# A change to a kernel

A Trainium2 kernel in raw Bass. Each change is traced through the code before it is run; then its result is given, and at the end why.

## The inputs

From the reference program:

~~~python
kernel_name = 'mk_gnn_preln_d4_gnn_r32_5a6da7'
~~~

The reference program's inputs, by name, type and shape:

~~~text
x: float32 [50000, 128]
src: int32 [25000]
dst: int32 [25000]
edge_attr_4: float32 [25000, 4]
L0_gnn_a_i: float32 [128]
L0_gnn_a_j: float32 [128]
L0_gnn_W: float32 [128, 128]
L1_gnn_agg_W: float32 [128, 128]
L1_gnn_agg_b: float32 [128]
L1_gnn_edge_W1: float32 [4, 128]
L1_gnn_edge_b1: float32 [128]
L1_gnn_edge_W2: float32 [128, 1]
L1_gnn_edge_b2: float32 [1]
L1_gnn_upd_W1: float32 [256, 128]
L1_gnn_upd_b1: float32 [128]
L1_gnn_upd_W2: float32 [128, 128]
L1_gnn_upd_b2: float32 [128]
L1_gnn_ln_g: float32 [128]
L1_gnn_ln_b: float32 [128]
L1_gnn_res_W: float32 [128, 128]
L2_gnn_W: float32 [128, 128]
L3_gnn_eps: float32 [1]
L3_gnn_W1: float32 [128, 256]
L3_gnn_b1: float32 [256]
L3_gnn_W2: float32 [256, 128]
L3_gnn_b2: float32 [128]
~~~

## The kernel

This version passes the check below. Parts that the changes do not touch are left out, as marked.

~~~python
from contextlib import ExitStack, contextmanager
import concourse.bass as bass
from concourse import mybir
F32 = mybir.dt.float32
BF16 = mybir.dt.bfloat16
I32 = mybir.dt.int32
ALU = mybir.AluOpType
ACT = mybir.ActivationFunctionType
N = 50000
E = 25000
D = 128
P = 128
ET = -(-E // P)
EP = ET * P
K = 4
EG = ET // K
GC = P * K
PN = P
GN = PN * K
NG = -(-N // GN)
NPAD = NG * GN
# ... lines 22 to 27 stand in the diff
NOWHERE = N + DUMP
LAST = N - (NG - 1) * GN
DW = D + 4
def ds(start, size):
    return bass.ds(start, size)
class Steps:
    def __init__(self, eng, sem, base, passed, between=()):
        self.eng, self.sem, self.value, self.passed, self.between = eng, sem, base, passed, list(between)
    def __call__(self, ins):
        ins.then_inc(self.sem, 1)
        self.value = self.value + 1
        if self.between:
            self.between.pop(0)()
        self.eng.wait_ge(self.sem, self.value)
    def rest(self):
        for emit in self.between:
            emit()
# ... lines 45 to 47 left out
    def __init__(self, t_, name, n, rows=P):
# ... lines 49 to 54 left out
def roots(dve, step, s, last, lo, hi):
    step(last)
    dve.sem_inc(step.passed, 1)
    v, a, y = (x[:, lo:hi] for x in (s.v, s.a, s.y))
    dve.tensor_scalar(s.nmr[:, lo:hi], s.st[:, lo:hi, 1], -1.0, None, ALU.mult)
# ... lines 60 to 70 left out
def over(eng, n, unroll, ahead, body):
    loops = (n - ahead) // unroll
    for g in range(unroll):
        body(g, g, 0)
    with eng.Fori(1, loops) as i:
        for b in range(unroll):
            body(unroll * i + b, b, i)
    for g in range(unroll * loops, n):
        body(g, g % unroll, g // unroll)
def wait(eng, s, value):
    if not isinstance(value, int) or value > 0:
        eng.wait_ge(s, value)
def there(g, n):
    return not isinstance(g, int) or 0 <= g < n
def program(nc, a, out):
    with ExitStack() as whole:
        bank = [whole.enter_context(nc.psum_tensor(f"bank{i}", [128, 512], F32)) for i in range(8)]
        def sb(name, shape, dt=F32, ctx=whole):
            return ctx.enter_context(nc.sbuf_tensor(name, shape, dt))
        def dram(name, rows, width=D):
            return nc.dram_tensor(name, (rows, width), F32, kind="Internal").ap()
        agg0 = dram("agg0", N + DUMP + 1)
# ... lines 93 to 99 left out
        ident = sb("ident", [128, 128])
        src_t = sb("src_t", [P, ET], I32)
        end_t = sb("end_t", [P, ET], I32)
        where_t = sb("where_t", [P, ET], I32)
        with semaphores(nc, whole) as sem:
            with ExitStack() as ctx:
                esb = lambda name, shape, dt=F32: sb(name, shape, dt, ctx)
                prepare(nc, a, sem, sb, bank, ident, src_t, end_t)
                m_dst = esb("m_dst", [P, ET * D])
                si = esb("si", [P, ET])
                sj = esb("sj", [P, ET])
                alpha = esb("alpha", [P, ET])
                src_p = esb("src_p", [P, ET], I32)
                dst_p = esb("dst_p", [P, ET], I32)
                src_k = esb("src_k", [P, ET], I32)
# ... lines 115 to 122 stand in the diff
        with semaphores(nc, whole) as sem:
            layer1_edges(nc, a, sem, sb, bank, ident, agg0, xs, x1, agg1, wrow, src_t, end_t, gates)
            layer1_nodes(nc, a, sem, sb, bank, ident, x1, agg1, x2)
        with semaphores(nc, whole, last=True) as sem:
            layer2(nc, a, sem, sb, bank, ident, x2, xe, out, src_t, where_t, gates)
            layer3(nc, a, sem, sb, bank, ident, table, xe, share, out, where_t, end_t, gates)
@contextmanager
def semaphores(nc, whole, last=False):
    with ExitStack() as ctx:
# ... lines 132 to 134 left out
            if name not in mine:
                mine[name] = (whole if pool else ctx).enter_context(nc.semaphore(name))
            return mine[name]
# ... lines 138 to 144 stand in the diff
            @block.sync
            def _(sp):
                clear(sp, 0)
# ... lines 148 to 158 left out
                clear(pe, 4)
def prepare(nc, a, sem, sb, bank, ident, src_t, end_t):
    with ExitStack() as ctx:
# ... lines 162 to 168 stand in the diff
                sp.dma_start(nxt_i[:, :], a["nxt_t"]).then_inc(loaded, 16)
                sp.dma_start(src_t[:, :], a["src_t"]).then_inc(loaded, 16)
            @block.gpsimd
            def _(pool):
                pool.memset(ident[:, :], 0.0).then_inc(made, 1)
                pool.wait_ge(made, 1)
                pool.affine_select(out=ident[:, :], in_=ident[:, :], compare_op=ALU.not_equal, fill=1.0,
                                   base=0, pattern=[[-1, 128]], channel_multiplier=1).then_inc(made, 1)
            @block.vector
            def _(dve):
                step = Steps(dve, step_s, 0, None)
                dve.wait_ge(loaded, 48)
                dve.tensor_copy(key[:, :], dst_i[:, :])
                step(dve.tensor_copy(nxt[:, :], nxt_i[:, :]))
                step(dve.tensor_tensor(isend[:, :], key[:, :], nxt[:, :], ALU.not_equal))
                step(dve.scalar_tensor_tensor(tmp[:, :], key[:, :], float(SKIP), isend[:, :], ALU.subtract, ALU.mult))
                step(dve.tensor_scalar(end_t[:, :], tmp[:, :], float(SKIP), None, ALU.add))
def edge_rows(nc, a, sem, sb, bank, ident, agg0, agg1, xs, m_dst, si, sj, src_p, dst_p, src_k, dst_k, ew_t):
    with ExitStack() as ctx:
        t_ = lambda name, shape, dt=F32: sb("a_" + name, shape, dt, ctx)
        zeros = t_("zeros", [PN, FILL * DW])
        R = 4
# ... lines 191 to 194 left out
        cur = [t_(f"cur{b}", [P, 2 * K], I32) for b in range(R)]
        ln = [Stats(t_, f"ln{b}", 2 * K) for b in range(2)]
        junk = t_("junk", [P, 2 * K, D])
# ... lines 198 to 210 left out
        stashed = [sem(f"a_stashed{b}") for b in range(R)]
        staged, stats, relued, dots, copied, step_s, hid_mm, hid_done, ew_mm = (
            sem("a_" + s) for s in ("staged", "stats", "relued", "dots", "copied", "step", "hid_mm", "hid_done", "ew_mm"))
# ... lines 214 to 220 stand in the diff
                sp.dma_start(src_p[:, :], a["src"].rearrange("(p t) -> p t", t=ET)).then_inc(consts, 16)
                sp.dma_start(dst_p[:, :], a["dst"].rearrange("(p t) -> p t", t=ET)).then_inc(consts, 16)
                sp.dma_start(src_k[:, :], a["src_k"].rearrange("(p t) -> p t", t=ET)).then_inc(consts, 16)
                sp.dma_start(dst_k[:, :], a["dst_k"].rearrange("(p t) -> p t", t=ET)).then_inc(consts, 16)
                sp.dma_start(ai[:, :], row("L0_gnn_a_i").broadcast_to([P, D])).then_inc(consts, 16)
                sp.dma_start(aj[:, :], row("L0_gnn_a_j").broadcast_to([P, D])).then_inc(consts, 16)
# ... lines 227 to 229 left out
                sp.dma_start(b2[:, :], row("L1_gnn_edge_b2").broadcast_to([P, 1])).then_inc(consts, 16)
                sp.dma_start(w0[:, :], a["L0_gnn_W"]).then_inc(consts, 16)
                sp.wait_ge(zeroed, 1)
                for r in range(0, (N + DUMP - NPAD) // REST, FILL):
                    n = min(FILL, (N + DUMP - NPAD) // REST - r)
                    sp.dma_start(agg0[NPAD + r * REST:NPAD + (r + n) * REST, :].rearrange("(p r) d -> p (r d)", r=n), zeros[0:REST, 0:n * D]).then_inc(filled, 16)
                def stash(j, b, i):
                    sp.wait_ge(gathered[b], 128 * (i + 1))
                    sp.dma_start(xs.rearrange("(p t) d -> p t d", t=ET)[:, ds(j * K, K), :], xg[b][:, K:2 * K, :]).then_inc(stashed[b], 16)
                def supply(j, b, i):
                    wait(sp, hid_mm, j - 1)
                    sp.dma_start(at[b % 2][:, :], a["attr"][:, ds(j * GC, GC)]).then_inc(attr[b % 2], 16)
                    for agg, width in ((agg0, D), (agg1, DW)):
                        sp.dma_start(agg[ds(j * P * FILL, P * FILL), :].rearrange("(p r) d -> p (r d)", r=FILL), zeros[:, 0:FILL * width]).then_inc(filled, 16)
                    if there(j - 1, EG):
                        stash(j - 1, (b - 1) % R, i if b else i - 1)
                over(sp, EG, R, 1, supply)
# ... lines 247 to 251 left out
            def _(pool):
                pool.memset(zeros[:, :], 0.0).then_inc(zeroed, 1)
                pool.wait_ge(consts, 176)
                def gather(j, b, i):
                    wait(pool, relued, 2 * K * (j - R + 1))
                    pool.sem_inc(passed, 1)
                    wait(pool, stashed[b], 16 * i)
                    pool.sem_inc(passed, 1)
                    pool.wait_ge(staged, 2 * j + 2)
                    pool.sem_inc(passed, 1)
# ... lines 262 to 267 left out
            def _(dve):
                dve.wait_ge(consts, 176)
                def dot(j, c):
                    def one(k, o, h, v):
                        ins = dve.scalar_tensor_tensor(junk[:, o + k, :], h, 1.0, v[:, :], ALU.mult, ALU.mult,
                                                       accum_out=sc[c][:, o + k:o + k + 1])
# ... lines 274 to 276 left out
                def stage(j, b):
                    dve.tensor_copy(cur[b][:, 0:K], dst_p[:, ds(j * K, K)]).then_inc(staged, 1)
                    dve.tensor_copy(cur[b][:, K:2 * K], src_p[:, ds(j * K, K)]).then_inc(staged, 1)
# ... lines 280 to 290 left out
                def group(j, b, i):
# ... lines 292 to 301 left out
                    dve.tensor_copy(sj[:, ds(j * K, K)], sc[c][:, K:2 * K]).then_inc(copied, 1)
                for b in range(R):
                    stage(b, b)
                dve.tensor_tensor(wi[:, :], w0[:, :], ident[:, :], ALU.add).then_inc(made_w, 1)
# ... lines 306 to 309 left out
            def _(act):
                act.wait_ge(consts, 176)
                def relu(j, b, i):
# ... lines 313 to 323 left out
                    act.activation(ht[c][:, :], bank[3][:, 0:GC], ACT.Copy).then_inc(evac, 1)
                    if there(j - 1, EG):
                        keep(j - 1, 1 - c)
                def keep(j, c):
                    act.wait_ge(prod, j + 1)
                    act.activation(m_dst[:, ds(j * K * D, K * D)], bank[4 + c][0:P, 0:K * D], ACT.Copy).then_inc(kept, 1)
# ... lines 330 to 334 left out
            def _(pe):
# ... lines 336 to 351 left out
                def weigh(j, b, i):
                    turn(j, b)
                    pe.wait_ge(hid_done, j + 1)
                    for k in range(K):
                        last = pe.matmul(bank[2][0:P, ds(j * K + k, 1)], hid[b][:, k * P:(k + 1) * P], w2[:, :],
# ... lines 357 to 364 left out
                over(pe, EG, 2, 2, weigh)
def softmax(nc, sem, sb, bank, ident, si, sj, dst_p, alpha, earlier, spare, share):
    with ExitStack() as ctx:
        t_ = lambda name, shape: sb("s_" + name, shape, F32, ctx)
        key, e, same, gate, f, f2, bk, w = (t_(n, [P, ET]) for n in ("key", "e", "same", "gate", "f", "f2", "bk", "w"))
        gate_b = t_("gate_b", [P, ET])
        cols = t_("cols", [P, 1])
        row = {n: t_("row_" + n, [1, 128]) for n in
               ("k0", "kl", "cont", "on", "g_on", "g_cont", "onb", "g_onb", "g_contb", "edge", "run", "enter", "rev")}
        step_s, rows_s, cols_s, e1, e2, made, shares, kept = (
# ... lines 375 to 381 stand in the diff
                sp.dma_start(share.rearrange("(p t) -> p t", t=ET), f[:, :]).then_inc(kept, 16)
# ... lines 383 to 395 stand in the diff
                step = Steps(dve, step_s, 0, None)
                def to_row(dst_row, col):
                    step(dve.tensor_copy(cols[:, :], col))
                    dve.sem_inc(rows_s, 1)
# ... lines 400 to 402 left out
                def to_col(src_row):
                    dve.sem_inc(rows_s, 1)
# ... lines 405 to 408 left out
                step(dve.tensor_copy(key[:, :], dst_p[:, :]))
                step(dve.tensor_tensor(f[:, :], si[:, :], sj[:, :], ALU.add))
                step(dve.scalar_tensor_tensor(e[:, :], f[:, :], 0.01, f[:, :], ALU.mult, ALU.max))
                dve.memset(same[:, :], 1.0)
                step(dve.tensor_tensor(gate_b[:, 1:ET], key[:, 1:ET], key[:, 0:ET - 1], ALU.is_equal))
                step(dve.tensor_copy(same[:, 1:ET], gate_b[:, 1:ET]))
                step(dve.tensor_scalar(gate[:, :], same[:, :], 1.0, BIG, ALU.subtract, ALU.mult))
                step(dve.memset(gate_b[:, :], 0.0))
                step(dve.tensor_copy(gate_b[:, 0:ET - 1], gate[:, 1:ET]))
                to_row(row["k0"], key[:, 0:1])
                to_row(row["kl"], key[:, ET - 1:ET])
                step(dve.memset(r["cont"], 0.0))
                step(dve.tensor_tensor(row["cont"][0:1, 1:P], row["k0"][0:1, 1:P], row["kl"][0:1, 0:P - 1], ALU.is_equal))
                step(dve.tensor_tensor(r["edge"], r["k0"], r["kl"], ALU.is_equal))
                step(dve.tensor_tensor(r["on"], r["edge"], r["cont"], ALU.mult))
                step(dve.tensor_scalar(r["g_on"], r["on"], 1.0, BIG, ALU.subtract, ALU.mult))
                step(dve.tensor_scalar(r["g_cont"], r["cont"], 1.0, BIG, ALU.subtract, ALU.mult))
# ... lines 426 to 446 left out
                dve.tensor_tensor(f[:, :], e[:, :], bk[:, :], ALU.subtract).then_inc(e1, 1)
                dve.wait_ge(e2, 1)
                def one_over_total(x):
                    step(dve.tensor_tensor_scan(f[:, :], same[:, :], x[:, :], 0.0, ALU.mult, ALU.add))
                    to_row(row["edge"], f[:, ET - 1:ET])
                    step(dve.tensor_tensor_scan(r["run"], r["on"], r["edge"], 0.0, ALU.mult, ALU.add))
                    step(dve.memset(r["enter"], 0.0))
                    step(dve.tensor_tensor(row["enter"][0:1, 1:P], row["run"][0:1, 0:P - 1], row["cont"][0:1, 1:P], ALU.mult))
                    to_col(row["enter"])
                    step(dve.tensor_tensor_scan(f[:, :], same[:, :], x[:, :], cols[:, 0:1], ALU.mult, ALU.add))
# ... lines 457 to 459 left out
                step(dve.tensor_tensor(alpha[:, :], w[:, :], f[:, :], ALU.mult))
                step(dve.memset(w[:, :], 1.0))
                one_over_total(w)
                dve.sem_inc(shares, 1)
# ... lines 464 to 468 left out
            def _(pe):
                for n, kind in enumerate(jobs):
                    pe.wait_ge(rows_s, n + 1)
                    if kind == "row":
                        pe.transpose(bank[0][0:1, 0:P], cols[:, 0:1], ident[0:P, 0:P]).then_inc(cols_s, 1)
                    else:
                        pe.transpose(bank[1][0:P, 0:1], row["enter"][0:1, 0:P], ident[0:1, 0:1]).then_inc(cols_s, 1)
def scatter_by_source(nc, a, sem, sb, bank, ident, agg0, m_dst, alpha, src_p, earlier, spare, ew_t, share, wrow):
# ... lines 477 to 489 stand in the diff
        added = sem("b_added", pool=True)
        HT = ET // 2
        share_r, w_r = t_("share_r", [HT, 2, P]), t_("w_r", [HT, 2, P])
# ... lines 493 to 506 stand in the diff
                sp.wait_ge(weights_out, 16)
            @block.gpsimd
            def _(pool):
                def scatter(j, b, i):
                    pool.wait_ge(indices, j + 1)
# ... lines 512 to 574 stand in the diff
        t_ = lambda name, shape, dt=F32: sb("e_" + name, shape, dt, ctx)
        R, S, B = 6, 3, 4
        ring, two, three = range(R), range(2), range(S)
        w, wa, bias = t_("w", [D, D]), t_("wa", [D, D]), t_("bias", [D, 1])
        from_i = [t_(f"from_i{b}", [P, K], I32) for b in ring]
        to_i = [t_(f"to_i{b}", [P, K], I32) for b in ring]
        keyrow = [t_(f"keyrow{b}", [P, GC + 1], I32) for b in two]
# ... lines 582 to 592 left out
        keys_in, weights_in = ([sem(f"e_{n}{b}") for b in two] for n in ("keys_in", "weights_in"))
        consts, from_set, to_set, gated, gelued, added, step_s, stats, relued, turned, evac, prod, silued, weighed, scanned, back, results = (
            sem("e_" + n) for n in ("consts", "from_set", "to_set", "gated", "gelued", "added", "step", "stats", "relued", "turned", "evac",
# ... lines 596 to 598 left out
        passed = sem("passed")
        flat = lambda t: t[:, :, :].rearrange("p k d -> p (k d)")
        NR = 2 * GN
# ... lines 602 to 608 stand in the diff
                    sp.dma_start(na[b][:, :, :], rows8(agg0, j)).then_inc(nodes_in[b], 16)
                    if isinstance(j, int) and j == EG - 1:
                        sp.dma_start(nx[b][0:real, :, :], a["x"][j * NR:N, :].rearrange("(p k) d -> p k d", k=2 * K)).then_inc(nodes_in[b], 16)
                    else:
                        sp.dma_start(nx[b][:, :, :], rows8(a["x"], j)).then_inc(nodes_in[b], 16)
                def load_rows(j, b):
                    wait(sp, relued, j - R + 1)
                    sp.dma_start(xr[b][:, :, :], xs[ds(j * GC, GC), :].rearrange("(k p) d -> p k d", p=P)).then_inc(rows_in[b], 16)
                def load_keys(j, b):
                    wait(sp, gated, j - 1)
                    sp.sem_inc(passed, 1)
                    sp.dma_start(keyrow[b % 2][:, :], a["dst_row"][ds(j * GC, GC + 1)].rearrange("(o e) -> o e", o=1)
                                 .broadcast_to([P, GC + 1])).then_inc(keys_in[b % 2], 16)
                    wait(sp, weighed, j - 1)
                    sp.dma_start(wb[b % 2][:, :], wrow[ds(j * GC, GC)].rearrange("(o e) -> o e", o=1)
                                 .broadcast_to([P, GC])).then_inc(weights_in[b % 2], 16)
# ... lines 625 to 627 left out
                def group(j, b, i):
                    if there(j + 1, EG):
                        load_keys(j + 1, b + 1)
# ... lines 631 to 651 left out
            def _(pool):
                def gather(j, b):
                    wait(pool, added, j - R + 1)
                    pool.sem_inc(passed, 1)
                    pool.wait_ge(from_set, j + 1)
                    pool.sem_inc(passed, 1)
# ... lines 658 to 661 left out
                def write(j, b):
                    pool.wait_ge(to_set, j + 1)
                    pool.sem_inc(passed, 1)
                    pool.wait_ge(results, j + 1)
                    pool.sem_inc(passed, 1)
                    for k in range(K):
                        pool.indirect_dma_start(
                            out=agg1[:, :], out_offset=bass.IndirectOffsetOnAxis(ap=to_i[b][:, k:k + 1], axis=0),
                            in_=res[b % S][:, k, :], in_offset=None, bounds_check=N - 1, oob_is_err=False).then_inc(written[b % S], 16)
                def group(j, b, i):
# ... lines 672 to 689 left out
            def _(dve):
                def set_from(j, b):
                    dve.tensor_copy(from_i[b][:, :], src_t[:, ds(j * K, K)]).then_inc(from_set, 1)
                def set_to(j, b, i):
                    wait(dve, written[b % S], 64 * (2 * i + b // S - 1))
                    dve.tensor_copy(to_i[b][:, :], end_t[:, ds(j * K, K)]).then_inc(to_set, 1)
                def gate(j, b, i):
                    dve.wait_ge(keys_in[b % 2], 16 * (R // 2 * i + b // 2 + 1))
                    k = keyrow[b % 2]
                    dve.tensor_tensor(gates[:, ds(j * GC, GC)], k[:, 1:GC + 1], k[:, 0:GC], ALU.is_equal).then_inc(gated, 1)
                def add(j, b, i):
                    dve.wait_ge(rows_in[b], 16 * (i + 1))
                    dve.wait_ge(gelued, j + 1)
                    dve.tensor_tensor(flat(xr[b]), flat(xr[b]), flat(ga[b]), ALU.add).then_inc(added, 1)
                def statistics(j, b, between):
# ... lines 705 to 707 left out
                    dve.wait_ge(added, j + 1)
# ... lines 709 to 716 left out
                def weigh(j, b, i):
                    dve.wait_ge(weights_in[b % 2], 16 * (R // 2 * i + b // 2 + 1))
                    dve.wait_ge(silued, j + 1)
                    dve.tensor_tensor(mt[b % 2][:, :], mt[b % 2][:, :], wb[b % 2][:, :], ALU.mult).then_inc(weighed, 1)
                def scan(j, b):
# ... lines 722 to 726 left out
                    dve.tensor_tensor_scan(run[b % 2][:, :], gates[:, ds(j * GC, GC)], mt[b % 2][:, :], before,
                                           ALU.mult, ALU.add).then_inc(scanned, 1)
                def group(j, b, i):
# ... lines 730 to 750 left out
            def _(act):
# ... lines 752 to 764 left out
                def evacuate(j, b):
                    act.wait_ge(turned, j + 1)
                    wait(act, prod, j - 1)
                    act.activation(ht[b % 2][:, :], bank[0][:, 0:GC], ACT.Copy).then_inc(evac, 1)
# ... lines 769 to 772 left out
                def take(j, b, i):
# ... lines 774 to 776 left out
                    act.activation(res[b % S][:, :, 0:D], bank[2 + b % 2][0:P, 0:K * D].rearrange("p (k d) -> p k d", k=K), ACT.Copy).then_inc(results, 1)
                def group(j, b, i):
# ... lines 779 to 802 left out
            def _(pe):
# ... lines 804 to 819 left out
                def group(j, b, i):
# ... lines 821 to 832 left out
def bias_parts(dve, step, made, row, part, split, ones):
# ... lines 834 to 843 left out
    dve.tensor_copy(split[64:65, :], part[64:65, :]).then_inc(made, 1)
def put_bias(pe, o, ones, split, rows=P):
    pe.matmul(o[0:rows, 0:K * D].rearrange("p (k d) -> p k d", k=K), ones[:, :],
              split[:, :].rearrange("p (o d) -> p o d", o=1).broadcast_to([65, K, D]), start=True, stop=False)
def layer1_nodes(nc, a, sem, sb, bank, ident, x1, agg1, x2):
    with ExitStack() as ctx:
        t_ = lambda name, shape, dt=F32: sb("d_" + name, shape, dt, ctx)
        R, Z, O = 8, 4, 4
# ... lines 852 to 868 left out
        consts, b2_in, gains_in, made, made_s, first_s, step_s, normed, turned, evac, mm, silued, mo, stats, onormed, scaled, shifted, sums = (
            sem("d_" + s) for s in ("consts", "b2_in", "gains_in", "made", "made_s", "first_s", "step_s", "normed", "turned", "evac",
                                    "mm", "silued", "mo", "stats", "onormed", "scaled", "shifted", "sums"))
        cleared, marked = sem("d_cleared"), sem("d_marked")
        passed = sem("passed")
        flat = lambda ap: ap.rearrange("p k d -> p (k d)")
        half = lambda tile, n: tile[:, n * K:(n + 1) * K, 0:D]
        rows8 = lambda ap, q: ap[ds(q * NR, NR), :].rearrange("(p k) d -> p k d", k=K2)
        def halves(eng, ahead, body):
            def both(q, b, i):
# ... lines 879 to 885 stand in the diff
                    sp.dma_start(x[b][:, :, :], rows8(x1, q)).then_inc(loaded[b], 16)
                    sp.dma_start(ag[b][:, :, :], rows8(agg1, q)).then_inc(loaded[b], 16)
                def move(q, b, i):
                    sp.wait_ge(sums, 2 * (q + 1))
                    sp.sem_inc(passed, 1)
# ... lines 891 to 894 left out
                row = lambda n, to: a[n].rearrange("(o d) -> o d", o=1).broadcast_to([to, D])
# ... lines 896 to 907 left out
                over(sp, NQ, R, R, move)
# ... lines 909 to 911 left out
            def _(pool):
                def mark(q, b, i):
                    pool.wait_ge(loaded[b], 32 * (i + 1))
                    pool.sem_inc(passed, 1)
                    wait(pool, stored[b % Z], 16 * (2 * i + b // Z))
                    pool.sem_inc(passed, 1)
# ... lines 918 to 923 left out
            def _(dve):
# ... lines 925 to 928 left out
                def finish(q, b, i):
                    for n in two:
                        dve.wait_ge(onormed, 2 * q + n + 1)
                        y = flat(yn[(2 * b + n) % O][:, :, :])
                        dve.tensor_tensor(y, y, flat(gain[:, :, :]), ALU.mult).then_inc(scaled, 1)
# ... lines 934 to 936 left out
                    for n in two:
# ... lines 938 to 940 left out
                        dve.tensor_tensor(zn, zn, yn[(2 * b + n) % O][:, :, :], ALU.add).then_inc(sums, 1)
                def group(q, b, i):
# ... lines 943 to 972 left out
            def _(act):
# ... lines 974 to 981 left out
                def evacuate(g, b, n):
                    act.wait_ge(turned, g + 1)
                    wait(act, mo, g - O + 1)
                    act.activation(ht[(2 * b + n) % O][:, :], bank[n][:, 0:GN], ACT.Copy).then_inc(evac, 1)
# ... lines 986 to 989 left out
                def out_normalize(g, q, b, n):
                    s, o = ln[b % 2], (2 * b + n) % O
                    act.wait_ge(stats, q + 4)
                    wait(act, sums, g - O + 1)
# ... lines 994 to 1015 left out
            def _(pe):
# ... lines 1017 to 1050 left out
                pe.wait_ge(made, 1)
                halves(pe, 1, body)
                outer(NG - 1, (NQ - 1) % R, 1)
class Node3:
    def __init__(self, t_, sem, nm):
# ... lines 1056 to 1059 left out
        self.consts, self.made, self.made_s = sem(nm + "consts"), sem(nm + "made"), sem(nm + "made_s")
    N_CONSTS = 16 * 6
    def load(self, sp, a):
        sp.dma_start(self.eps1[:, :], a["L3_gnn_eps"].rearrange("(o d) -> o d", o=1).broadcast_to([D, 1])).then_inc(self.consts, 16)
        sp.dma_start(self.b2[:, :], a["L3_gnn_b2"].rearrange("(o d) -> o d", o=1).broadcast_to([65, D])).then_inc(self.consts, 16)
# ... lines 1065 to 1069 left out
        step = Steps(dve, self.made_s, 0, None)
# ... lines 1071 to 1085 left out
def layer2(nc, a, sem, sb, bank, ident, x2, xe, out, src_t, where_t, gates):
    with ExitStack() as ctx:
        t_ = lambda name, shape, dt=F32: sb("m_" + name, shape, dt, ctx)
        R, S, B = 6, 3, 4
# ... lines 1090 to 1092 left out
        pairs = t_("pairs", [P, EG * 2 * K], I32)
        from_i = [t_(f"from_i{b}", [P, 2 * K], I32) for b in range(R)]
# ... lines 1095 to 1108 left out
        w_in, from_set, cleared, step_s, stats, relued, turned, evac, prod, scanned, back, results = (
# ... lines 1110 to 1113 left out
        passed = sem("passed")
        flat = lambda ap: ap.rearrange("p k d -> p (k d)")
        half = lambda tile, n: tile[:, n * K:(n + 1) * K, 0:D]
        NR = 2 * GN
# ... lines 1118 to 1124 stand in the diff
                    sp.dma_start(nx[b][:, :, :], rows8(x2, j)).then_inc(nodes_in[b], 16)
                def keep(j, b):
                    sp.wait_ge(results, j + 1)
                    sp.dma_start(xe[ds(j * GC, GC), :].rearrange("(p k) d -> p k d", k=K), res[b % S][:, :, :]).then_inc(kept[b % S], 16)
                def store(j, b):
                    sp.wait_ge(nsums, 2 * (j + 1))
                    if isinstance(j, int) and j == EG - 1:
                        sp.dma_start(out[j * NR:N, :].rearrange("(p k) d -> p k d", k=2 * K), z[b % S][0:real, :, :]).then_inc(stored[b % S], 16)
# ... lines 1133 to 1146 left out
                over(sp, EG, R, R, move)
# ... lines 1148 to 1153 left out
            def _(pool):
                def gather(j, b):
                    wait(pool, results, j - R + 1)
                    pool.sem_inc(passed, 1)
                    pool.wait_ge(from_set, j + 1)
                    pool.sem_inc(passed, 1)
# ... lines 1160 to 1163 left out
                def group(j, b, i):
# ... lines 1165 to 1172 left out
            def _(dve):
                def set_from(j, b):
                    dve.tensor_copy(from_i[b][:, :], pairs[:, ds(j * 2 * K, 2 * K)]).then_inc(from_set, 1)
# ... lines 1176 to 1197 left out
                def scan(j, b):
# ... lines 1199 to 1202 left out
                    dve.tensor_tensor_scan(run[b % 2][:, :], gates[:, ds(j * GC, GC)], bank[1][:, 0:GC], before,
                                           ALU.mult, ALU.add).then_inc(scanned, 1)
                def group(j, b, i):
# ... lines 1206 to 1236 left out
            def _(act):
# ... lines 1238 to 1251 left out
                def evacuate(j, b):
                    act.wait_ge(turned, j + 1)
                    wait(act, prod, j - 1)
                    act.activation(ht[b % 2][:, :], bank[0][:, 0:GC], ACT.Copy).then_inc(evac, 1)
                def node_evacuate(j, n):
                    act.wait_ge(nturned, 2 * j + n + 1)
                    wait(act, nmm, 2 * (j - 1) + n + 1)
                    act.activation(nt[n][:, :], bank[3][:, 0:GC], ACT.Copy).then_inc(nevac, 1)
# ... lines 1260 to 1268 left out
                def group(j, b, i):
# ... lines 1270 to 1287 left out
            def _(pe):
# ... lines 1289 to 1320 left out
                def group(j, b, i):
# ... lines 1322 to 1332 left out
                pe.wait_ge(n3.made, 1)
                over(pe, EG, R, 1, group)
                turn_back(EG - 1, (EG - 1) % R)
def layer3(nc, a, sem, sb, bank, ident, table, xe, share, out, where_t, end_t, gates):
    with ExitStack() as ctx:
        t_ = lambda name, shape, dt=F32: sb("n_" + name, shape, dt, ctx)
        R, S, B = 6, 3, 4
        HT = ET // 2
        two, three = range(2), range(S)
        n3 = Node3(t_, sem, "n_")
        share_r, share_t = t_("share_r", [HT, 2, P]), t_("share_t", [P, ET])
        from_i = [t_(f"from_i{b}", [P, K], I32) for b in range(R)]
        to_i = [t_(f"to_i{b}", [P, K], I32) for b in three]
# ... lines 1346 to 1354 left out
        share_in, share_turned, share_set, from_set, to_set, step_s, stats, relued, turned, scanned, rst, mm, relu2, mo, raw, results = (
            sem("n_" + n) for n in ("share_in", "share_turned", "share_set", "from_set", "to_set", "step", "stats", "relued", "turned",
                                    "scanned", "rst", "mm", "relu2", "mo", "raw", "results"))
# ... lines 1358 to 1364 stand in the diff
                    wait(sp, results, j - R + 1)
                    sp.dma_start(xd[b][:, :, :], xe[ds(j * GC, GC), :].rearrange("(p k) d -> p k d", k=K)).then_inc(rows_in[b], 16)
                def group(j, b, i):
# ... lines 1368 to 1373 left out
                over(sp, EG, R, B, group)
            @block.gpsimd
            def _(pool):
                def gather(j, b):
                    wait(pool, relued, j - R + 1)
                    pool.sem_inc(passed, 1)
                    pool.wait_ge(from_set, j + 1)
                    pool.sem_inc(passed, 1)
# ... lines 1382 to 1385 left out
                def write(j, b):
                    pool.wait_ge(to_set, j + 1)
                    pool.sem_inc(passed, 1)
                    pool.wait_ge(results, j + 1)
                    pool.sem_inc(passed, 1)
                    for k in range(K):
                        pool.indirect_dma_start(
                            out=out[:, :], out_offset=bass.IndirectOffsetOnAxis(ap=to_i[b % S][:, k:k + 1], axis=0),
                            in_=res[b % S][:, k, :], in_offset=None, bounds_check=N - 1, oob_is_err=False).then_inc(written[b % S], 16)
                def group(j, b, i):
# ... lines 1396 to 1407 left out
            def _(dve):
                def set_from(j, b):
                    dve.tensor_copy(from_i[b][:, :], where_t[:, ds(j * K, K)]).then_inc(from_set, 1)
                def set_to(j, b, i):
                    wait(dve, written[b % S], 64 * (2 * i + b // S))
                    dve.tensor_copy(to_i[b % S][:, :], end_t[:, ds(j * K, K)]).then_inc(to_set, 1)
                def statistics(j, b, i, between):
# ... lines 1415 to 1427 left out
                    dve.tensor_tensor(s.y[:, 0:K], s.y[:, 0:K], part, ALU.mult).then_inc(stats, 1)
                    step.rest()
                def scan(j, b):
# ... lines 1431 to 1433 left out
                    dve.tensor_tensor_scan(run[b % 2][:, :], gates[:, ds(j * GC, GC)], bank[0][:, 0:GC], before,
                                           ALU.mult, ALU.add).then_inc(scanned, 1)
                def combine(j, b):
                    wait(dve, mm, j - 1)
                    dve.wait_ge(scanned, j + 1)
                    dve.scalar_tensor_tensor(rt[b % 2][:, :], bank[3][:, 0:GC], n3.eps1[:, 0:1], run[b % 2][:, :],
                                             ALU.mult, ALU.add).then_inc(rst, 1)
# ... lines 1441 to 1443 left out
                def group(j, b, i):
# ... lines 1445 to 1468 left out
            def _(act):
# ... lines 1470 to 1486 left out
                def group(j, b, i):
# ... lines 1488 to 1495 left out
            def _(pe):
# ... lines 1497 to 1512 left out
                def group(j, b, i):
# ... lines 1514 to 1521 left out
                pe.wait_ge(n3.made, 1)
# ... lines 1523 to 1555 left out
~~~

## The check

Each version is built for the chip and then run in the instruction-level simulator with its race detector on. The run must end, and the outputs must be finite and agree with the reference within bounds. A version can fail by a data race, a semaphore race, a deadlock, NaN or inf, wrong values, a read of memory that it has not written, or a refusal by the build. The simulator fills memory that was never written with NaN and refuses most reads of bytes that still belong to an earlier tile.

## Change 1, to the kernel above

~~~diff
--- before.py
+++ after.py
@@ -22,6 +22,9 @@
 EPS = 1e-5
 BIG = 1e38
 W = 3
+KB = 7
+GB = ET // KB
+CB = P * KB
 DUMP = W * K * P
 SKIP = 1 << 24
 FILL = 8
@@ -115,8 +118,8 @@
                 dst_k = esb("dst_k", [P, ET], I32)
                 ew_t = esb("ew_t", [P, ET])
                 edge_rows(nc, a, sem, sb, bank, ident, agg0, agg1, xs, m_dst, si, sj, src_p, dst_p, src_k, dst_k, ew_t)
-                earlier = esb("earlier", [P, K, K, P])
-                spare = esb("spare_rows", [P, K])
+                earlier = esb("earlier", [P, KB, P])
+                spare = esb("spare_rows", [P, KB])
                 softmax(nc, sem, sb, bank, ident, si, sj, dst_k, alpha, earlier, spare, share)
                 scatter_by_source(nc, a, sem, sb, bank, ident, agg0, m_dst, alpha, src_k, earlier, spare, ew_t, share, wrow)
         gates = sb("gates", [P, EP], BF16)
@@ -138,7 +141,7 @@
         yield sem
         if last:
             return
-        with nc.Block() as block:
+        with nc.Block(no_gpsimd_drain=True) as block:
             def clear(eng, part):
                 for s in list(known.values())[part::5]:
                     eng.sem_clear(s)
@@ -162,7 +165,7 @@
         loaded, made, step_s = sem("p_loaded"), sem("p_made"), sem("p_step")
         dst_i, nxt_i = sb("dst_i", [P, ET], I32, ctx), sb("nxt_i", [P, ET], I32, ctx)
         key, nxt, isend, tmp = (sb(n, [P, ET], F32, ctx) for n in ("key", "nxt", "isend", "tmp"))
-        with nc.Block() as block:
+        with nc.Block(no_gpsimd_drain=True) as block:
             @block.sync
             def _(sp):
                 sp.dma_start(dst_i[:, :], a["dst_t"]).then_inc(loaded, 16)
@@ -214,7 +217,7 @@
         passed = sem("passed")
         REST = 80
         assert EG * FILL * P == NPAD and (N + DUMP - NPAD) % REST == 0
-        with nc.Block() as block:
+        with nc.Block(no_gpsimd_drain=True) as block:
             @block.sync
             def _(sp):
                 row = lambda n: a[n].rearrange("(o d) -> o d", o=1)
@@ -375,7 +378,7 @@
             sem("s_" + n) for n in ("step", "rows", "cols", "e1", "e2", "made", "shares", "kept"))
         counts = {"step": 0, "t": 0}
         jobs = []
-        with nc.Block() as block:
+        with nc.Block(no_gpsimd_drain=True) as block:
             @block.sync
             def _(sp):
                 sp.wait_ge(shares, 1)
@@ -383,13 +386,11 @@
                 sp.wait_ge(kept, 16)
             @block.gpsimd
             def _(pool):
-                pool.memset(earlier[:, :, :, :], 1.0).then_inc(made, 1)
+                pool.memset(earlier[:, :, :], 1.0).then_inc(made, 1)
                 pool.wait_ge(made, 1)
-                for k in range(K):
-                    last = pool.affine_select(out=earlier[:, k, :, :], in_=earlier[:, k, :, :], compare_op=ALU.is_gt, fill=0.0,
-                                              base=k * P, pattern=[[-P, K], [-1, P]], channel_multiplier=1)
-                last.then_inc(made, 1)
-                pool.iota(spare[:, :], pattern=[[P, K]], base=N, channel_multiplier=1,
+                pool.affine_select(out=earlier[:, KB - 1, :], in_=earlier[:, KB - 1, :], compare_op=ALU.is_ge, fill=0.0,
+                                   base=0, pattern=[[-1, P]], channel_multiplier=1).then_inc(made, 1)
+                pool.iota(spare[:, :], pattern=[[P, KB]], base=N, channel_multiplier=1,
                           allow_small_or_imprecise_dtypes=True).then_inc(made, 1)
             @block.vector
             def _(dve):
@@ -477,13 +478,13 @@
     with ExitStack() as ctx:
         t_ = lambda name, shape, dt=F32: sb("b_" + name, shape, dt, ctx)
         key = t_("key", [P, ET])
-        keyrow = [t_(f"keyrow{b}", [P, GC], I32) for b in range(2)]
-        same = [t_(f"same{b}", [P, K, GC]) for b in range(2)]
-        junk = t_("junk", [P, K, GC])
-        cnt, pick, diff = ([t_(f"{n}{b}", [P, K]) for b in range(2)] for n in ("cnt", "pick", "diff"))
-        idx = [t_(f"idx{b}", [P, K], I32) for b in range(2)]
-        msg = [t_(f"msg{b}", [P, K, D]) for b in range(2)]
-        tot = [t_(f"tot{b}", [P, K, D]) for b in range(2)]
+        keyrow = [t_(f"keyrow{b}", [P, CB], I32) for b in range(2)]
+        same = [[t_(f"same{b}_{k}", [P, k + 1, P]) for k in range(KB)] for b in range(2)]
+        cnt, pick, diff = ([t_(f"{n}{b}", [P, KB]) for b in range(2)] for n in ("cnt", "pick", "diff"))
+        idx = [t_(f"idx{b}", [P, KB], I32) for b in range(2)]
+        msg = [t_(f"msg{b}", [P, KB, D]) for b in range(2)]
+        tot = [t_(f"tot{b}", [P, KB, D]) for b in range(2)]
+        H = KB - K
         keys_in = [sem(f"b_keys_in{b}") for b in range(2)]
         step_s, msgs, summed, totals, indices, first = (
             sem("b_" + s) for s in ("step", "msgs", "summed", "totals", "indices", "first"))
@@ -493,14 +494,14 @@
         share_in, ew_turned, weights, weights_out = (sem("b_" + n) for n in ("share_in", "ew_turned", "weights", "weights_out"))
         rows2 = lambda ap: ap.rearrange("(h q p) -> q h p", h=2, p=P)
         passed = sem("passed")
-        with nc.Block() as block:
+        with nc.Block(no_gpsimd_drain=True) as block:
             @block.sync
             def _(sp):
                 def load_keys(j, b, i):
                     wait(sp, msgs, j - 1)
-                    sp.dma_start(keyrow[b][:, :], a["src_p"][ds(j * K, K), :].rearrange("(o k) p -> o (k p)", o=1)
-                                 .broadcast_to([P, GC])).then_inc(keys_in[b], 16)
-                over(sp, EG, 2, 1, load_keys)
+                    sp.dma_start(keyrow[b][:, :], a["src_p"][ds(j * KB, KB), :].rearrange("(o k) p -> o (k p)", o=1)
+                                 .broadcast_to([P, CB])).then_inc(keys_in[b], 16)
+                over(sp, GB, 2, 1, load_keys)
                 sp.dma_start(share_r[:, :, :], rows2(share)).then_inc(share_in, 16)
                 sp.wait_ge(weights, 1)
                 sp.dma_start(rows2(wrow), w_r[:, :, :]).then_inc(weights_out, 16)
@@ -512,63 +513,61 @@
                     pool.sem_inc(passed, 1)
                     pool.wait_ge(totals, j + 1)
                     pool.sem_inc(passed, 1)
-                    wait(pool, added, 64 * j)
-                    pool.sem_inc(passed, 1)
-                    for k in range(K):
+                    wait(pool, added, 16 * KB * j)
+                    pool.sem_inc(passed, 1)
+                    for k in range(KB):
                         pool.indirect_dma_start(
                             out=agg0[:, :], out_offset=bass.IndirectOffsetOnAxis(ap=idx[b][:, k:k + 1], axis=0),
                             in_=tot[b][:, k, :], in_offset=None, compute_op=ALU.add).then_inc(added, 16)
-                over(pool, EG, 2, 1, scatter)
-                pool.wait_ge(added, 64 * EG)
+                over(pool, GB, 2, 1, scatter)
+                pool.wait_ge(added, 16 * KB * GB)
             @block.vector
             def _(dve):
                 dve.tensor_copy(key[:, :], src_p[:, :]).then_inc(first, 1)
                 dve.wait_ge(first, 1)
                 def group(j, b, i):
-                    step = Steps(dve, step_s, j * 4, passed)
+                    step = Steps(dve, step_s, j * 3, passed)
                     wait(dve, summed, j - 1)
                     dve.wait_ge(keys_in[b], 16 * (i + 1))
-                    for k in range(K):
-                        t = j * K + k
+                    for k in range(KB):
+                        t = j * KB + k
                         dve.tensor_scalar(msg[b][:, k, :], m_dst[:, ds(t * D, D)], alpha[:, ds(t, 1)], None, ALU.mult)
-                        last = dve.tensor_scalar(same[b][:, k, :], keyrow[b][:, :], key[:, ds(t, 1)], None, ALU.is_equal)
+                        last = dve.scalar_tensor_tensor(same[b][k][:, :, :].rearrange("p o q -> p (o q)"), keyrow[b][:, 0:(k + 1) * P],
+                                                        key[:, ds(t, 1)], earlier[:, KB - 1 - k:KB, :].rearrange("p o q -> p (o q)"),
+                                                        ALU.is_equal, ALU.mult, accum_out=cnt[b][:, k:k + 1])
                     step(last)
                     dve.sem_inc(msgs, 1)
-                    for k in range(K):
-                        last = dve.scalar_tensor_tensor(junk[:, k, :], same[b][:, k, :], 1.0,
-                                                        earlier[:, k, :, :].rearrange("p j q -> p (j q)"),
-                                                        ALU.mult, ALU.mult, accum_out=cnt[b][:, k:k + 1])
-                    step(last)
-                    dve.tensor_scalar(pick[b][:, :], cnt[b][:, :], 0.5, None, ALU.is_lt)
-                    step(dve.tensor_tensor(diff[b][:, :], key[:, ds(j * K, K)], spare[:, :], ALU.subtract))
+                    dve.tensor_scalar(pick[b][:, :], cnt[b][:, :], 1.5, None, ALU.is_lt)
+                    step(dve.tensor_tensor(diff[b][:, :], key[:, ds(j * KB, KB)], spare[:, :], ALU.subtract))
                     step(dve.tensor_tensor(cnt[b][:, :], diff[b][:, :], pick[b][:, :], ALU.mult))
-                    wait(dve, added, 64 * (j - 1))
+                    wait(dve, added, 16 * KB * (j - 1))
                     dve.tensor_tensor(idx[b][:, :], cnt[b][:, :], spare[:, :], ALU.add).then_inc(indices, 1)
-                over(dve, EG, 2, 1, group)
+                over(dve, GB, 2, 1, group)
                 dve.wait_ge(share_in, 16)
                 dve.wait_ge(ew_turned, 1)
                 dve.tensor_tensor(w_r[:, :, :].rearrange("q h p -> q (h p)"), share_r[:, :, :].rearrange("q h p -> q (h p)"),
-                                  bank[2][0:HT, 0:2 * P], ALU.mult).then_inc(weights, 1)
+                                  bank[4][0:HT, 0:2 * P], ALU.mult).then_inc(weights, 1)
             @block.scalar
             def _(act):
                 def sums_out(j, b, i):
                     act.wait_ge(summed, j + 1)
-                    wait(act, added, 64 * (j - 1))
-                    act.activation(tot[b][:, :, :].rearrange("p k d -> p (k d)"), bank[b][0:P, 0:K * D], ACT.Copy).then_inc(totals, 1)
-                over(act, EG, 2, 1, sums_out)
+                    wait(act, added, 16 * KB * (j - 1))
+                    act.activation(tot[b][:, 0:K, :].rearrange("p k d -> p (k d)"), bank[2 * b][0:P, 0:K * D], ACT.Copy)
+                    act.activation(tot[b][:, K:KB, :].rearrange("p k d -> p (k d)"), bank[2 * b + 1][0:P, 0:H * D], ACT.Copy).then_inc(totals, 1)
+                over(act, GB, 2, 1, sums_out)
             @block.tensor
             def _(pe):
                 def sums(j, b, i):
                     pe.wait_ge(msgs, j + 1)
                     wait(pe, totals, j - 1)
-                    for o in range(K):
-                        for k in range(K):
-                            last = pe.matmul(bank[b][0:P, o * D:(o + 1) * D], same[b][:, k, o * P:(o + 1) * P],
-                                             msg[b][:, k, :], start=(k == 0), stop=(k == K - 1))
+                    for o in range(KB):
+                        for k in range(o, KB):
+                            last = pe.matmul(bank[2 * b + o // K][0:P, o % K * D:(o % K + 1) * D], same[b][k][:, o, :],
+                                             msg[b][:, k, :], start=(k == o), stop=(k == KB - 1))
                     last.then_inc(summed, 1)
-                over(pe, EG, 2, 1, sums)
+                over(pe, GB, 2, 1, sums)
                 for h in range(2):
-                    last = pe.transpose(bank[2][0:HT, h * P:(h + 1) * P], ew_t[:, h * HT:(h + 1) * HT], ident[:, :])
+                    last = pe.transpose(bank[4][0:HT, h * P:(h + 1) * P], ew_t[:, h * HT:(h + 1) * HT], ident[:, :])
                 last.then_inc(ew_turned, 1)
 def layer1_edges(nc, a, sem, sb, bank, ident, agg0, xs, x1, agg1, wrow, src_t, end_t, gates):
     with ExitStack() as ctx:
@@ -602,7 +601,7 @@
         rows8 = lambda ap, j: ap[ds(j * NR, NR), :].rearrange("(p k) d -> p k d", k=2 * K)
         real = (N - (EG - 1) * NR) // (2 * K)
         assert EG * NR == NPAD and real * 2 * K == N - (EG - 1) * NR
-        with nc.Block() as block:
+        with nc.Block(no_gpsimd_drain=True) as block:
             @block.sync
             def _(sp):
                 def load_nodes(j, b):
@@ -879,7 +878,7 @@
                 for n in two:
                     body(2 * q + n, q, b, n, i)
             over(eng, NQ, R, ahead, both)
-        with nc.Block() as block:
+        with nc.Block(no_gpsimd_drain=True) as block:
             @block.sync
             def _(sp):
                 def load(q, b):
@@ -1118,7 +1117,7 @@
         rows8 = lambda ap, j: ap[ds(j * NR, NR), :].rearrange("(p k) d -> p k d", k=2 * K)
         real = (N - (EG - 1) * NR) // (2 * K)
         assert EG * NR == NPAD and real * 2 * K == N - (EG - 1) * NR
-        with nc.Block() as block:
+        with nc.Block(no_gpsimd_drain=True) as block:
             @block.sync
             def _(sp):
                 def load_nodes(j, b):
@@ -1358,7 +1357,7 @@
         passed = sem("passed")
         flat = lambda ap: ap.rearrange("p k d -> p (k d)")
         N_STATS = STATS + 1
-        with nc.Block() as block:
+        with nc.Block(no_gpsimd_drain=True) as block:
             @block.sync
             def _(sp):
                 def load_rows(j, b):
~~~

### Trace

1. The diff, in order.
   - Constants KB, GB and CB are added.
   - `earlier` shrinks to [P, KB, P] and `spare` grows to [P, KB].
   - Every printed `nc.Block()` becomes `nc.Block(no_gpsimd_drain=True)`, in the clearing block, prepare, edge_rows, softmax, scatter and the layers.
   - softmax builds the mask with one memset and one `affine_select`, and `spare` with one `iota`, all on `made`.
   - scatter_by_source gets wider tiles, seven `same` tiles per buffer, no `junk`, and counts rescaled to 16*KB.
   - Its DVE work becomes one `scalar_tensor_tensor` per k with `accum_out`, and three steps per group instead of four.
   - ACT evacuates with two activations; PE uses banks 2b and 2b+1, and the turned weights move to bank 4.

2. Trip counts. ET = ceil(25000/128) = 196, GB = 28, CB = 896, and 28*7 = 196 leaves no remainder. `over(…, 28, 2, 1, …)` gives loops = 13: bodies 0 and 1, then i = 1..12 covering g = 2..25, then 26 and 27 with b = 0, 1 and i = 13. All five engines use the same call. The last key slice is rows 189..195 of `src_p`, in range.

3. Mask. Is the new triangle right? `affine_select` keeps 1.0 where p - q >= 0 in slot 6; slots 0..5 stay 1. For k, `earlier[:, 6-k:7, :]` holds k slots of ones and then the triangle.
   - k = 0 sees only the triangle against columns 0..127.
   - k = 6 sees six full slots and the triangle.
   So `cnt` counts equal keys at positions (o,q) <= (k,p), itself included. A first occurrence gives 1, and `1.5, None, ALU.is_lt` matches that. The old strict mask used 0.5.

4. Sums. Does masking `same` spoil the totals? The output at (o,q) is the sum over k >= o of masked equality times msg, which covers every edge at or after (o,q). For a first occurrence that is the whole group total. Later occurrences hold a partial sum, and their index is the spare row. The loop `range(o, KB)` skips exactly the blocks with k < o, which have no `same[b][k][:, o, :]`. The values are right.

5. PSUM flags. `start=(k == o)` and `stop=(k == KB - 1)`: o = 6 is one matmul with both. Each o finishes before the next begins in its bank, so a later start clears bits without touching finished data, as the Trainium skill's PSUM page says. Columns are (o%4)*128: bank 2b holds o = 0..3, bank 2b+1 holds 4..6. ACT reads 512 and 384 columns, matching K and H = 3.

6. Bank sharing. PE waits `totals, j - 1` before group j, so group j-2's banks were evacuated. Group j-1 uses the other pair, so ACT reading 2,3 meets PE writing 0,1. Does `totals` on the second activation cover the first? The skill's PSUM page gives ScalarE a strict FIFO queue, and the increment fires on completion of the later one. Bank 4 is touched here only by the transposes and DVE's final product, which waits `ew_turned`.

7. Scatter indices. Spare rows run from 50000 to 50000 + 6*128 + 127 = 50895, below N + DUMP = 51536. Fill covers them: NPAD = 50176 in the main part, then 1360 rows in 17 lots of 80. Can two of a group's seven accumulating DMAs hit one row? Only the first occurrence gets the real key, and each other position has its own spare row. Across groups, `wait(pool, added, 16 * KB * j)` is 112*j, exactly all earlier ones. The final wait is 112*28 = 3136. No lost add.

8. Reuse of buffers.
   - `idx` and `tot` wait for 112*(j-1), the end of group j-2.
   - `same` and `msg` wait for `summed` >= j-1, meaning 0..j-2 are finished.
   - `keyrow` reload waits `msgs` >= j-1, which rises after the step that follows the final keyrow read.
   - `cnt[b]`, still read by group j-2's unstepped `idx` write, is rewritten in j; group j-1's steps on DVE lie between, and DVE is FIFO.

9. DVE steps. Three steps remain: `last`, `diff`, `cnt`; base j*3 gives 1..3, then 4..6, up to 84. `pick` reads `cnt` after the first step. `pick` is issued ahead of `diff`, so the `diff` wait covers it. The removed step guarded only the old separate count. The order closes.

10. Operands. The new instruction mixes int32 `keyrow` and fp32 `earlier`; the skill's VectorE page says integers are converted and exact below 2^24, and keys stay near 51536. All tensors start at partition 0. The scan on BF16 `gates` already mixes widths with fp32 data. Output and accumulator are fp32. `(k+1)*128` elements match on all three operands, 128 to 896.

11. Space. Per partition, the new scatter tiles are keyrow 7168, same 28672, msg 7168, tot 7168, about 50.2 KB. `m_dst` takes 100352, index and edge tiles about 8.6 KB, and the rest about 7 KB. The total is near 166 KB of 208 KiB.

12. The drain. Which Pool writes cross a block's end without a printed waiter? In prepare, `affine_select` raises `made` to 2 and no one waits for 2; `ident` is read by DVE and PE in edge_rows. In softmax, `earlier` and `spare` raise `made` to 3, and the printed softmax lines wait only for 1; the scatter DVE reads both. Earlier these rested on the block's end. The flag drops the Pool drain; the blocks still end, and nothing printed shows that the meeting of the engines goes with it. Whether that meeting still covers Pool completion is not printed, and the Trainium skill does not say. Pool's scatter DMAs have an explicit final wait on `added`; the tails of layers 1 and 3 on Pool are left out. This stays a possible data race, not an established one.

13. Weighing. Counts, mask, indices, banks, steps and space all close. The riskiest new access is the DVE read of `earlier` and `spare` in scatter, ordered only by the end of softmax's block; next is the accumulated `same` with its narrowed matmuls, closed by `range(o, KB)`. If the change fails, a data race over those Pool-written constants would come first. With no printed line showing the block's join removed, a pass is forecast.

Verdict before the run: it passes the check (chance of passing: 75 in 100).

### Result

The version failed with a data race.

~~~text
RaceCondition: Single-core race (core 0)
READ(ident) without proper synchronization with prior op WRITE(ident) which is Pool instruction #7, but this READ is only synchronized with Pool instructions through #5.
Prior Instruction I-59 :  PL TensorScalarAffineSelect out=[dt.float32@ident_set:[[128, 128], [1, 128]]] in=[R[Pool_val_1065353216_60], dt.float32@ident_set:[[128, 128], [1, 128]]] base=0 pattern=[[-1, 128]] channel_multiplier=1 compare_op=AluOpType.not_equal fill_value=nan  update:S[p_made]++1
Current Instruction I-601 : DVE TensorTensor out=[dt.float32@a_wi_set:[[128, 128], [1, 128]]] in=[dt.float32@a_w0_set:[[128, 128], [1, 128]], dt.float32@ident_set:[[128, 128], [1, 128]]] op=AluOpType.add  update:S[a_made_w]++1
~~~

## Trying a fix

Step 12 found it: I-59, Pool #7, writes `ident`; I-601 in edge_rows is synchronized only through Pool #5. Pool itself must wait for `made` 2 before prepare ends, covering every reader; likewise `made` 3 in softmax, for `earlier` and `spare`.

~~~diff
--- before.py
+++ after.py
@@ -178,4 +178,5 @@
                 pool.affine_select(out=ident[:, :], in_=ident[:, :], compare_op=ALU.not_equal, fill=1.0,
                                    base=0, pattern=[[-1, 128]], channel_multiplier=1).then_inc(made, 1)
+                pool.wait_ge(made, 2)
             @block.vector
             def _(dve):
@@ -393,4 +394,5 @@
                 pool.iota(spare[:, :], pattern=[[P, KB]], base=N, channel_multiplier=1,
                           allow_small_or_imprecise_dtypes=True).then_inc(made, 1)
+                pool.wait_ge(made, 3)
             @block.vector
             def _(dve):
~~~

Each wait counts all increments Pool makes: two in prepare, three in softmax. Neither can deadlock, since every increment comes from an earlier Pool instruction. Pool then reaches the block's end only after its writes are complete, so the join carries them to the readers. No space or count changes. The remaining risk is a Pool tail in left-out lines, or a semaphore cleared without the drain; both look less likely than a pass. Chance of passing: 82 in 100.

The patched version passed the check.

The pass confirms that Pool's own waits on `made`, followed by the block's end, order the `ident` write before its readers; the patched version was not run on a chip. The patch cures the fault and keeps every `no_gpsimd_drain=True`. It gives up only Pool's freedom to leave the two blocks before those writes complete. Pool's own wait is not the only possible cure: a wait for `made` 2 in each engine that reads `ident`, before its first read, would order the same write. No run tested the softmax wait alone, so its need is not proven.

## Why change 1 failed

The message names no drain, but with the diff and the patch that passed it gives the deciding rule: a block's end without the drain does not cover Pool's last instruction if no engine has waited for it by then. The PSUM page agrees in kind: a sequencer waits for dispatch, not completion, whereas a drain waits for an idle engine. Before the change, the Pool drain protected these writes. A chip is exposed in principle, but `w0` arrives by DMA later than a short select probably ends, so actual harm is not settled.

The trace in hindsight. Step 12 found the right place: "`affine_select` raises `made` to 2 and no one waits for 2; `ident` is read by DVE and PE in edge_rows." Step 13 then let the block's end stand in for completion and forecast a pass with "no printed line showing the block's join removed". The argument's name says what goes: the Pool drain. By the PSUM page's rule, only a drain, or an increment that is attached to an engine instruction and waited for, shows an engine's work complete. A join of sequencers alone could not cover the select, and this should have weighed against a pass. The patched version keeps the join and puts the missing wait in front of it.

Step 13 also ranked `earlier` and `spare` first, although `ident` is read earlier. Whether those two would also race was not shown: the failing run stopped at `ident`, and the patched version adds softmax's wait together with that of `prepare`.

Step 8's reason for `cnt` is not contradicted. The VectorE page's warning is about a read after a write, while this is a write after a read on one in-order engine, with group j-1's waited steps between.

To carry over. When a change removes a Pool drain at block ends, list each block's Pool accesses that no wait yet covers. For each that a later block's access conflicts with, look for a wait on its completion, either by Pool or another engine before the block's end or by the other engine before its access.
